# A change to a kernel

A Trainium2 kernel in raw Bass. Each change is traced through the code before it is run; then its result is given, and at the end why.

## The inputs

From the reference program:

~~~python
kernel_name = 'mk_audio_tower_d1_tok_audfeat1024_r4_a3ce44'
~~~

The reference program's inputs, by name, type and shape:

~~~text
x: float32 [64, 2, 4096]
L0_tok_W_embed: float32 [32, 2, 7]
L0_tok_b_embed: float32 [32]
L0_tok_W_proj: float32 [128, 512, 1]
L0_tok_b_proj: float32 [128]
L0_attn_W_in: float32 [256, 1024]
L0_attn_conv_w: float32 [512, 1, 4]
L0_attn_conv_b: float32 [512]
L0_attn_W_xproj: float32 [512, 33]
L0_attn_w_dt: float32 [512]
L0_attn_b_dt: float32 [512]
L0_attn_A_log: float32 [512, 16]
L0_attn_D_param: float32 [512]
L0_attn_W_out: float32 [512, 256]
L0_ffn_w_gate: float32 [256, 8]
L0_ffn_wi: float32 [8, 256, 512]
L0_ffn_wg: float32 [8, 256, 512]
L0_ffn_wo: float32 [8, 512, 256]
~~~

## The kernel

This version passes the check below. Parts that the changes do not touch are left out, as marked.

~~~python
from contextlib import ExitStack
import concourse.bass as bass
from concourse import mybir
ALU = mybir.AluOpType
ACT = mybir.ActivationFunctionType
AX_X = mybir.AxisListType.X
F32 = mybir.dt.float32
BF16 = mybir.dt.bfloat16
I32 = mybir.dt.int32
U32 = mybir.dt.uint32
P = 128
def audio_tower(nc, x, W_embed, b_embed, W_proj, b_proj, W_in, conv_w, conv_b, W_xproj, w_dt, b_dt, A_log,
                D_param, W_out, w_gate, wi, wg, wo, out):
    B, CI, L = x.shape
    CM, _, KW = W_embed.shape
    PAD = KW // 2
    T = W_proj.shape[0]
    DS = W_proj.shape[1] // CM
    C = L // DS
    WIN = DS + KW - 1
    KX = CI * WIN + 1
    DI = W_out.shape[0]
    NCH = DI // P
    NK = C // P
    S = A_log.shape[1]
    TAPS = conv_w.shape[2]
    R = 2 * S + 1
    E = w_gate.shape[1]
    H = wi.shape[2]
    NH = H // P
    GB = 4
    GT = GB * T
# ... lines 33 to 36 left out
    ROW = C + 2
    TOKENS = B * T
    REG = TOKENS + P
    NT = -(-(2 * TOKENS // P + E - 1) // 4) * 4
    MW = 2 * NK * H + NH * C
# ... lines 42 to 46 left out
    assert T == P and GT == 512 and C == 256 and NCH == 4 and G % 2 == 0 and S == 16 and H == 512
    rows_dram = nc.dram_tensor("expert_rows", [E * REG + P, ROW], F32).ap()
    ssm_dram = nc.dram_tensor("ssm_rows", [G, R, GT], F32).ap()
    h_dram = nc.dram_tensor("h_saved_rows", [G, P, GB * C], F32).ap()
    with ExitStack() as ctx:
        def sb(name, shape, dt=F32):
            return ctx.enter_context(nc.sbuf_tensor(name, shape, dt))
        def sem(name):
            return ctx.enter_context(nc.semaphore(name))
# ... lines 56 to 59 left out
        w_out_sb = sb("w_out_sb", [P, NCH, C])
# ... lines 61 to 64 left out
        w_eff = sb("w_eff", [KX, T])
# ... lines 66 to 77 left out
        tokf = sb("tokf", [P, GB])
# ... lines 79 to 88 left out
        soft = sb("soft", [P, NCH, GT])
        u = sb("u", [P, NCH, GT])
        z = sb("z", [P, NCH, GT])
        yz = sb("yz", [P, NCH, GT])
        hc = [sb(f"hc{i}", [P, 2, GT]) for i in range(2)]
        XI = T + TAPS - 1
# ... lines 95 to 97 left out
        hnew = sb("hnew", [P, GB, C])
        hres = sb("hres", [P, GB, C])
        xw = sb("xw", [P, GB, NK, KX])
        xn = sb("xn", [P, GB, C])
        xnt = sb("xnt", [P, NK, GT])
        h2 = sb("h2", [P, GB, C])
        xt = [hres[0:KX, 2 * m:2 * m + 2, :].rearrange("p b c -> p (b c)") for m in range(2)]
        row = sb("row", [P, GB, ROW])
        xn2t = xn[:, :, :].rearrange("p (k b) c -> p k (b c)", k=NK)
        total = sb("total", [P, 2, GB])
        squares = sb("squares", [P, 2, GB])
        veps = sb("veps", [P, 2, GB])
        rstd = sb("rstd", [P, 2, GB])
        negm = sb("negm", [P, 2, GB])
        shift = sb("shift", [P, 2, GB])
        lmax = sb("lmax", [P, GB])
        esum = sb("esum", [P, GB])
        einv = sb("einv", [P, GB])
        second = sb("second", [P, GB])
        esecond = sb("esecond", [P, GB])
# ... lines 118 to 123 stand in the diff
        wp_sb = z[:, 3, :]
        wpt = u[:, 0, :].rearrange("p (j t) -> p j t", j=NJ)
        ne = sb("ne", [1, E])
        ebase = sb("ebase", [P, E])
        jlim = sb("jlim", [1, TOKENS // P])
        tile_no = sb("tile_no", [1, NT])
        cmp1 = z[0:1, 0, 0:E * (TOKENS // P)].rearrange("p (e j) -> p e j", e=E)
        cmp2 = z[0:1, :, :].rearrange("p c t -> p (c t)")[:, 0:NT * E].rearrange("p (i e) -> p i e", e=E)
        cmp3 = u[0:1, :, :].rearrange("p c t -> p (c t)")[:, 0:NT * E].rearrange("p (i e) -> p i e", e=E)
        nt = sb("nt", [1, E])
        ones_e = sb("ones_e", [1, E])
        tend = sb("tend", [1, E])
        e_of, t_of, r_of, b_of = (hnew[0:1, i, 0:NT] for i in range(4))
        tab = sb("tab", [1, 2, NT + 4], I32)
        pad_at = sb("pad_at", [1, E], I32)
        pad_row = sb("pad_row", [P, ROW])
        XB = 4
        xg = [flat(delta[:, :, :])[:, i * ROW:(i + 1) * ROW] for i in range(XB)]
        xgt = [xnt[:, i, 0:C] for i in range(2)]
# ... lines 143 to 148 left out
        psum = ctx.enter_context(nc.psum_tensor("psum", [P, 8, 512], F32))
        dA = [psum[:, 2 * i:2 * i + 2, :] for i in range(2)]
        yacc = [psum[:, 4, :], psum[:, 7, :]]
        bank_a, bank_b = psum[:, 5, :], psum[:, 6, :]
        emb_pair = [bank_a, bank_b]
        ON_POOL = {12: flat(hres[:, :, :]), 15: flat(hnew[:, :, :]), 18: flat(yz[:, 2:4, :]), 21: flat(u[:, 0:2, :]),
                   23: flat(h2[:, :, :]), 26: flat(xn[:, :, :])}
# ... lines 156 to 165 left out
        def scratch(i):
            return bank_b[:, (2 + i) * GB * E:(3 + i) * GB * E].rearrange("p (b e) -> p b e", b=GB)
        r_ex, r_sub, r_key, r_rest, r_eq, r_pos = (scratch(i) for i in range(6))
        r_at = bank_b[:, 8 * GB * E:10 * GB * E].rearrange("p (k b e) -> p k b e", k=2, b=GB)
        r_slot = bank_b[:, 10 * GB * E:10 * GB * E + 2 * GB].rearrange("p (k b) -> p k b", k=2)
        pg = [psum[:, 0, :], psum[:, 1, :]]
        pu = [psum[:, 2, :], psum[:, 3, :]]
        py = [psum[:, 4, 0:C], psum[:, 5, 0:C]]
# ... lines 174 to 202 left out
        pow2 = sem("pow2")
# ... lines 204 to 213 left out
        z_free = sem("z_free")
# ... lines 215 to 229 left out
        delta_ready = sem("delta_ready")
# ... lines 231 to 238 left out
        gate_done = sem("gate_done")
        o_full = sem("o_full")
        h2_ready = sem("h2_ready")
        h2_stored = sem("h2_stored")
        row_ready = sem("row_ready")
        t_full = sem("t_full")
        xn2t_ready = sem("xn2t_ready")
        l_full = sem("l_full")
        lsub_ready = sem("lsub_ready")
        lexp_ready = sem("lexp_ready")
        second_exp = sem("second_exp")
        mask_ready = sem("mask_ready")
        n_full = sem("n_full")
# ... lines 252 to 257 stand in the diff
        padded = sem("padded")
        w_loaded = sem("w_loaded")
        tab_ready = sem("tab_ready")
        pad_ready = sem("pad_ready")
        tile_loaded = [sem(f"tile_loaded{i}") for i in range(XB)]
        xg_turned = sem("xg_turned")
        xgt_ready = sem("xgt_ready")
        meta_ready = sem("meta_ready")
        gate_full = sem("gate_full")
        up_full = sem("up_full")
        silu_ready = sem("silu_ready")
        act_ready = sem("act_ready")
# ... lines 270 to 288 left out
        def load_windows(eng, g, batches):
            for b in batches:
                def win(first_row, rows_, cut, width):
                    at0 = first_row * DS - PAD + cut
                    src = x[bass.ds(g * GB + b, 1), :, at0:at0 + width]
                    return bass.AP(tensor=src.tensor, offset=src.offset,
# ... lines 295 to 304 left out
        def _(sp):
# ... lines 306 to 308 left out
            for s in range(DS):
                j, q = s // SPC, s % SPC
                dst = band[q * CM:(q + 1) * CM, j, 0:CI * WIN].rearrange("p (c w) -> p c w", c=CI)[:, :, s:s + KW]
                sp.dma_start(dst, W_embed).then_inc(s_emb, 16)
# ... lines 313 to 320 left out
            def save_h(g):
                sp.wait_ge(emb_free, 2 * (g + 1))
                sp.dma_start(h_dram[bass.ds(g, 1), :, :].rearrange("a p c -> (a p) c"),
                             hnew[:, :, :].rearrange("p b c -> p (b c)")).then_inc(h_saved, 16)
            def load_hres(g, saves):
# ... lines 326 to 328 left out
                sp.dma_start(hres[:, :, :].rearrange("p b c -> p (b c)"),
                             h_dram[bass.ds(g, 1), :, :].rearrange("a p c -> (a p) c")).then_inc(hres_loaded, 16)
            def store_h2(g):
                sp.wait_ge(h2_ready, 2 * g + 2)
                sp.dma_start(out[bass.ds(g * GB, GB), :, :].rearrange("b o l -> o b l"), h2[:, :, :])\
                    .then_inc(h2_stored, 16)
            def spread(dst, g, first, count):
                src = ssm_dram[bass.ds(g, 1), first:first + count, :]
                return sp.dma_start(dst, bass.AP(tensor=src.tensor, offset=src.offset, ap=[[0, P], [1, count * GT]]))
            def share_ssm(g):
                sp.wait_ge(ssm_done, g + 1)
                sp.dma_start(ssm_dram[bass.ds(g, 1), :, :].rearrange("a r t -> (a r) t"), ssm_sb[:, :])\
# ... lines 341 to 361 left out
            sp.dma_start(rows_dram[E * REG:E * REG + P, :], pad_row[:, :]).then_inc(padded, 16)
# ... lines 363 to 397 left out
            for e in range(E):
                r = sp.value_load(pad_at[0:1, e:e + 1], min_val=0, max_val=E * REG)
                sp.dma_start(rows_dram[bass.ds(r, P), :], pad_row[:, :]).then_inc(padded, 16)
            sp.wait_ge(tab_ready, 1)
            sp.wait_ge(padded, 16 * (E + 1))
            sp.wait_ge(scattered, 16 * 2 * GB * G)
            def load_tile(i, k, first):
# ... lines 405 to 407 left out
                r = sp.value_load(tab[0:1, 1, bass.ds(i, 1)], min_val=0, max_val=E * REG)
                sp.dma_start(xg[k], rows_dram[bass.ds(r, P), :]).then_inc(tile_loaded[k], 16)
# ... lines 410 to 417 left out
        def _(pool):
# ... lines 419 to 426 left out
            for dst, src in ((cb, conv_b), (wdt, w_dt), (bdt, b_dt), (dpar, D_param)):
                pool.dma_start(dst[:, :], src.rearrange("(c p) -> p c", p=P), allow_slow_non_contiguous=True)\
# ... lines 429 to 431 left out
            pool.dma_start(w_out_sb[:, :, :], W_out.rearrange("(c p) n -> p c n", p=P)).then_inc(s_wts, 16)
# ... lines 433 to 441 left out
            pool.iota(tokf[:, :], pattern=[[P, GB]], base=0, channel_multiplier=1,
# ... lines 443 to 445 left out
            def rsqrt(g, which, ready, done):
                pool.wait_ge(ready, g + 1)
                pool.tensor_scalar(veps[:, which, :], squares[:, which, :], 1.0 / C, EPS, ALU.mult, ALU.add)\
                    .then_inc(pow_step[which], 1)
                pool.wait_ge(pow_step[which], 2 * g + 1)
                pool.tensor_tensor(rstd[:, which, :], veps[:, which, :], half[:, :], ALU.pow)\
                    .then_inc(pow_step[which], 1)
                pool.wait_ge(pow_step[which], 2 * g + 2)
                pool.tensor_tensor(shift[:, which, :], negm[:, which, :], rstd[:, which, :], ALU.mult)\
                    .then_inc(done, 1)
            def add_delta(g, c):
# ... lines 457 to 461 left out
                pool.tensor_tensor(delta[:, c, :], delta[:, c, :], soft[:, c, :], ALU.add).then_inc(delta_ready, 1)
            def make_u(g, par, c):
                pool.wait_ge(delta_ready, NCH * g + c + 1)
# ... lines 465 to 467 left out
                pool.tensor_tensor(u[:, c, :], delta[:, c, :], xc[par][:, c, :], ALU.mult).then_inc(u_ready, 1)
            def make_dbx(g, k):
# ... lines 470 to 475 left out
                if g == 0 and k == 0:
                    two = u[:, 0, :].rearrange("p (a t) -> p a t", a=1).broadcast_to([P, 2, GT])
                    pool.tensor_tensor(dBx[0][:, 0:2, :], two, b_rep[:, 0:2, :], ALU.mult).then_inc(dbx_first, 1)
                    pool.tensor_tensor(dBx[0][:, 2:4, :], two, b_rep[:, 2:4, :], ALU.mult).then_inc(dbx_ready, 1)
                    return
                rep = u[:, c, :].rearrange("p (a t) -> p a t", a=1).broadcast_to([P, QN, GT])
                pool.tensor_tensor(dBx[k % 2], rep, b_rep[:, q * QN:(q + 1) * QN, :], ALU.mult).then_inc(dbx_ready, 1)
            def first_row(g):
                pool.wait_ge(slot_ready, g + 1)
                pool.wait_ge(row_ready, g + 1)
                pool.tensor_copy(row[:, :, C:C + 1].bitcast(I32), tokf[:, :].rearrange("p (b a) -> p b a", a=1))\
                    .then_inc(tok_step, 1)
                pool.tensor_copy(row[:, :, C + 1:C + 2], einv[:, :].rearrange("p (b a) -> p b a", a=1))\
                    .then_inc(first_set, 1)
                pool.wait_ge(tok_step, g + 1)
                pool.tensor_scalar(tokf[:, :], tokf[:, :], float(GT), 1.0, ALU.add, ALU.mult)
            def second_row(g):
                pool.wait_ge(scattered, 16 * (2 * GB * g + GB))
                pool.wait_ge(second_exp, g + 1)
                pool.tensor_tensor(row[:, :, C + 1:C + 2], einv[:, :].rearrange("p (b a) -> p b a", a=1),
                                   esecond[:, :].rearrange("p (b a) -> p b a", a=1), ALU.mult).then_inc(second_set, 1)
            def times_c(g, k):
# ... lines 498 to 501 left out
                pool.tensor_tensor(ON_POOL[k], ON_POOL[k], flat(c_rep[:, 2 * j:2 * j + 2, :]), ALU.mult).then_inc(hc_pool, 1)
            def scatter(g, k, b0):
                if b0 == 0:
                    pool.wait_ge((first_set, second_set)[k], g + 1)
                for b in (b0, b0 + 1):
                    pool.indirect_dma_start(
                        out=rows_dram[:, :], out_offset=bass.IndirectOffsetOnAxis(ap=slot[:, k, b:b + 1], axis=0),
                        in_=row[:, b, :], in_offset=None).then_inc(scattered, 16)
            def step(g, par, first, second, more, last):
                add_delta(g, 0)
                make_u(g, par, 0)
                for k in range(UN):
# ... lines 514 to 518 left out
                        add_delta(g, c)
                        make_u(g, par, c)
                    if not second:
                        if k == 2:
                            first_row(g - 2)
                        if k in (2, 3):
                            scatter(g - 2, 0, 2 * (k - 2))
                        if k == 4:
                            second_row(g - 2)
                        if k in (4, 5):
                            scatter(g - 2, 1, 2 * (k - 4))
                    if k == 8 and not first:
# ... lines 531 to 547 stand in the diff
            pool.wait_ge(h2_stored, 16 * G)
            def add_tile(i, k, first):
                pool.wait_ge(y_ready, i + 1)
                if not first:
                    pool.wait_ge(added, 16 * i)
                pool.sem_inc(passed, 1)
                pool.indirect_dma_start(
                    out=out.rearrange("b o l -> (b o) l"),
                    out_offset=bass.IndirectOffsetOnAxis(ap=tok_id[k][:, 0:1], axis=0), in_=yt[k % 2],
                    in_offset=None, bounds_check=TOKENS - 1, oob_is_err=False, compute_op=ALU.add).then_inc(added, 16)
            for k in range(XB):
                add_tile(k, k, k == 0)
# ... lines 560 to 563 left out
        def _(actq):
# ... lines 565 to 567 left out
            actq.activation(wpt.rearrange("p j t -> p (j t)"), bank_a, ACT.Copy).then_inc(s_wptc, 1)
            actq.wait_ge(s_weff, 1)
            actq.activation(w_eff[:, :], bank_b[0:KX, 0:T], ACT.Copy).then_inc(s_weffc, 1)
            def evac_xt(g, m):
                actq.wait_ge(tx_full, 2 * g + m + 1)
                if m == 0:
                    ahead(actq, h2_ready, 2 * (g - 2))
                    ahead(actq, sum_done, HU * (g - 2) + nth_sum[12] + 1)
                nc.scalar.activation(xt[m], bank_a[0:KX, :], ACT.Copy).then_inc(tx_free, 1)
            def evac_h(g, m):
# ... lines 578 to 581 left out
                for b in (2 * m, 2 * m + 1):
                    last = nc.scalar.activation(hnew[:, b, :], bank_a[:, (b % 2) * C:(b % 2 + 1) * C], ACT.Identity,
                                                accum_out=total[:, 0, b:b + 1])
                last.then_inc(emb_free, 1)
            def total_h2(g, m):
                actq.wait_ge(h2_ready, 2 * g + m + 1)
# ... lines 588 to 590 left out
                for b in (2 * m, 2 * m + 1):
                    last = nc.scalar.activation(xn[:, b, :], h2[:, b, :], ACT.Identity,
                                                accum_out=total[:, 1, b:b + 1])
                last.then_inc(totalled, 1)
            def centre(g, which):
# ... lines 596 to 598 left out
                else:
                    actq.wait_ge(totalled, 2 * g + 2)
                    ahead(actq, pow2, g)
                nc.scalar.activation(negm[:, which, :], total[:, which, :], ACT.Copy, scale=-1.0 / C)\
                    .then_inc(centred[which], 1)
            def spread_of(g, which, part):
                actq.wait_ge(centred[which], g + 1)
                src = (hnew, h2)[which]
# ... lines 607 to 610 left out
                for b in (2 * part, 2 * part + 1):
                    last = nc.scalar.activation(xn[:, b, :], src[:, b, :], ACT.Square, bias=negm[:, which, b:b + 1],
# ... lines 613 to 619 left out
            def norm1(g, part):
# ... lines 621 to 625 left out
                for b in (2 * part, 2 * part + 1):
                    last = nc.scalar.activation(xn[:, b, :], hnew[:, b, :], ACT.Identity, scale=rstd[:, 0, b:b + 1],
                                                bias=shift[:, 0, b:b + 1])
                if part == 1:
                    last.then_inc(xn_ready, 1)
            def evac_xnt(g, k):
                actq.wait_ge(xnt_full, NK * g + k + 1)
                nc.scalar.activation(xnt[:, k, :], bank_a, ACT.Copy).then_inc(xnt_free, 1)
            def evac_xi(g, c, bank=bank_a):
                actq.wait_ge(xi_full, NCH * g + c + 1)
                ahead(actq, conv_full, NCH * g + c - 1)
                nc.scalar.activation(xi[c % 2][:, :, TAPS - 1:XI], bank.rearrange("p (b t) -> p b t", b=GB), ACT.Copy)\
                    .then_inc(xi_done, 1)
            def evac_conv(g, par, c, bank=bank_a):
# ... lines 640 to 643 left out
                nc.scalar.activation(xc[par][:, c, :], bank, ACT.Identity, bias=cb[:, c:c + 1]).then_inc(conv_done, 1)
            def conv_silu_first(c, bank):
                actq.wait_ge(conv_full, c + 1)
                done = xc_ready if c == NCH - 1 else xc_first
                nc.scalar.activation(xc[0][:, c, :], bank, ACT.Silu, bias=cb[:, c:c + 1]).then_inc(conv_done, 1)
                actq.wait_ge(conv_done, c + 1)
                actq.sem_inc(done, 1)
            def evac_ssm_first():
                actq.wait_ge(ssm_full, 1)
                nc.scalar.activation(ssm_sb[:, :], ssm_bank[0:R, :], ACT.Copy).then_inc(ssm_done, 1)
            def softplus_first():
                actq.wait_ge(draw_loaded, 16)
                nc.scalar.activation(soft[:, 0, :], draw[:, :], ACT.Abs, scale=wdt[:, 0:1], bias=bdt[:, 0:1])\
                    .then_inc(abs_first, 1)
                actq.wait_ge(abs_first, 1)
                nc.scalar.activation(soft[:, 0, :], soft[:, 0, :], ACT.Exp, scale=-1.0).then_inc(sexp_first, 1)
                actq.wait_ge(sexp_first, 1)
                nc.scalar.activation(soft[:, 0, :], soft[:, 0, :], ACT.Ln, bias=1.0).then_inc(ln_first, 1)
                softplus_relu(0, 0)
                evac_z(0, 0)
                for c in range(1, NCH):
                    nc.scalar.activation(soft[:, c, :], draw[:, :], ACT.Abs, scale=wdt[:, c:c + 1],
                                         bias=bdt[:, c:c + 1]).then_inc(abs_ready, 1)
            def softplus_exp_rest():
                actq.wait_ge(abs_ready, NCH - 1)
                nc.scalar.activation(soft[:, 1:, :], soft[:, 1:, :], ACT.Exp, scale=-1.0).then_inc(sexp_ready, 1)
            def softplus_ln_rest():
                actq.wait_ge(sexp_ready, 1)
                nc.scalar.activation(soft[:, 1:, :], soft[:, 1:, :], ACT.Ln, bias=1.0).then_inc(ln_ready, 1)
# ... lines 673 to 675 left out
            def evac_ssm(g):
                actq.wait_ge(ssm_full, g + 1)
                ahead(actq, ssm_stored, 16 * g)
                nc.scalar.activation(ssm_sb[:, :], bank_a[0:R, :], ACT.Copy).then_inc(ssm_done, 1)
            def softplus_abs(g, c):
                if c == 0:
                    actq.wait_ge(draw_loaded, 16 * (g + 1))
                    ahead(actq, delta_ready, NCH * g)
                nc.scalar.activation(soft[:, c, :], draw[:, :], ACT.Abs, scale=wdt[:, c:c + 1], bias=bdt[:, c:c + 1])\
                    .then_inc(abs_ready, 1)
            def softplus_exp(g):
                actq.wait_ge(abs_ready, NCH * (g + 1) - 1)
                nc.scalar.activation(soft[:, :, :], soft[:, :, :], ACT.Exp, scale=-1.0).then_inc(sexp_ready, 1)
            def softplus_ln(g):
                actq.wait_ge(sexp_ready, g + 1)
                nc.scalar.activation(soft[:, :, :], soft[:, :, :], ACT.Ln, bias=1.0).then_inc(ln_ready, 1)
            def softplus_relu(g, c):
                ahead(actq, u_ready, NCH * (g - 1) + c + 1)
                ahead(actq, dA_ready, HU * (g - 1) + HC * (c + 1))
                nc.scalar.activation(delta[:, c, :], draw[:, :], ACT.Relu, scale=wdt[:, c:c + 1], bias=bdt[:, c:c + 1])\
                    .then_inc(relu_ready, 1)
            def evac_z(g, c):
                actq.wait_ge(z_full, NCH * g + c + 1)
                ahead(actq, gate_done, NCH * (g - 1) + c + 1)
                nc.scalar.activation(z[:, c, :], bank_a, ACT.Copy).then_inc(z_free, 1)
            def silu_z(g):
                actq.wait_ge(z_free, NCH * (g + 1))
                nc.scalar.activation(z[:, :, :], z[:, :, :], ACT.Silu).then_inc(z_ready, 1)
            def exps(g, k):
                c, j = k // HC, k % HC
                if j == 0:
                    actq.wait_ge(delta_ready, NCH * g + c + 1)
# ... lines 708 to 713 left out
                dst = dA[k % 2]
                nc.scalar.activation(dst.rearrange("p i (b t) -> p (i b) t", b=GB)[:, :, 0:1],
                                     zeros[:, :].rearrange("p (b a) -> p b a", a=1), ACT.Copy)
                for i in range(2):
                    n = 2 * j + i
                    o = dst[:, i, :].rearrange("p (b t) -> p b t", b=GB)[:, :, 1:T]
                    d = delta[:, c, :].rearrange("p (b t) -> p b t", b=GB)[:, :, 1:T]
                    last = nc.scalar.activation(o, d, ACT.Exp, scale=a_neg[:, c, n:n + 1])
                last.then_inc(dA_ready, 1)
            def norm2(g, part):
                if part == 0:
                    actq.wait_ge(pow2, g + 1)
                    ahead(actq, scattered, 16 * 2 * GB * g)
                for b in (2 * part, 2 * part + 1):
                    last = nc.scalar.activation(row[:, b, 0:C], h2[:, b, :], ACT.Identity, scale=rstd[:, 1, b:b + 1],
                                                bias=shift[:, 1, b:b + 1])
                if part == 1:
                    last.then_inc(row_ready, 1)
            def evac_xn2t(g, k):
# ... lines 733 to 738 stand in the diff
            def second_gate(g):
                actq.wait_ge(dv, ROUTER * g + 7)
                ahead(actq, second_set, g)
                nc.scalar.activation(esecond[:, :], second[:, :], ACT.Exp).then_inc(second_exp, 1)
            def front():
                for m in range(2):
                    evac_xt(0, m)
                for m in range(2):
                    evac_h(0, m)
                stats(0, 0)
                actq.wait_ge(s_par, 16 * N_PAR)
# ... lines 750 to 766 left out
            def step(g, par, first, second, more, last):
                for k in range(HU):
# ... lines 769 to 791 left out
                    if not first:
# ... lines 793 to 803 left out
                        if k in (16, 17):
                            norm2(g - 1, k - 16)
# ... lines 806 to 827 left out
                            softplus_exp(g + 1)
                        if k == 28:
                            softplus_ln(g + 1)
                        if k in (26, 29):
                            softplus_relu(g + 1, (26, 29).index(k))
                        if k in (29, 31):
                            evac_z(g + 1, (k - 29) // 2)
                    if more and k in (30, 31):
                        spread_of(g + 2, 0, k - 30)
            def tail(g):
                total_h2(g, 0)
                total_h2(g, 1)
# ... lines 840 to 850 stand in the diff
            actq.wait_ge(s_diag, N_DIAG + 1)
            exps(0, 0)
            softplus_exp_rest()
            evac_z(0, 1)
            steps(step, tail)
            def evac_x(i, k):
                actq.wait_ge(xg_turned, i + 1)
                if not (isinstance(i, int) and i < 2):
                    actq.wait_ge(up_full, i - 1)
                nc.scalar.activation(xgt[k % 2], px[:, 0:C], ACT.Copy).then_inc(xgt_ready, 1)
            def silu(i, k):
                actq.wait_ge(gate_full, i + 1)
# ... lines 863 to 865 left out
            def weigh(i, k):
# ... lines 867 to 870 left out
                nc.scalar.activation(yt[k % 2], py[k % 2], ACT.Copy, scale=tok_w[k][:, 0:1]).then_inc(y_ready, 1)
# ... lines 872 to 885 left out
        def _(dve):
# ... lines 887 to 899 left out
            dve.memset(pad_row[:, C:C + 1].bitcast(I32), TOKENS).then_inc(s_set, 1)
            def scan(g, k):
# ... lines 902 to 907 left out
                src = flat(dBx[(k // 2) % 2][:, 2 * (k % 2):2 * (k % 2) + 2, :])
# ... lines 909 to 913 left out
                nc.vector.tensor_tensor_scan(out_, h, src, 0.0, ALU.mult, ALU.add).then_inc(scan_done, 1)
            def state_free(g, k):
                if k == 12:
                    if g == 0:
                        dve.wait_ge(emb_free, 4)
                    else:
                        dve.wait_ge(h2_ready, 2 * g)
# ... lines 921 to 923 left out
                if k == 18:
                    ahead(dve, o_full, 2 * g)
                if k == 21:
                    dve.wait_ge(dbx_ready, UN * g + 2 * NQ)
                if k == 23:
                    ahead(dve, row_ready, g)
# ... lines 930 to 933 left out
            def times_c(g, k):
# ... lines 935 to 938 left out
                if k < HC and (k % 2 == 0 or k - 1 in ON_POOL):
                    dve.wait_ge(c_loaded[k // 2], 16 * (g + 1))
                if n >= 2:
                    dve.wait_ge(sum_done, HU * g + nth_sum[OWN[n - 2]] + 1)
                else:
                    ahead(dve, sum_done, HU * (g - 1) + nth_sum[OWN[NOWN + n - 2]] + 1)
                nc.vector.tensor_tensor(flat(hc[n % 2][:, :, :]), flat(dA[k % 2]), flat(c_rep[:, 2 * j:2 * j + 2, :]),
                                        ALU.mult).then_inc(hc_ready, 1)
            def gate_y(g, c):
                dve.wait_ge(sum_done, HU * g + LAST_SUM[c] + 1)
                if c == 0:
# ... lines 950 to 956 stand in the diff
                    ahead(dve, h2_stored, 16 * g)
# ... lines 958 to 964 stand in the diff
                return ap.rearrange("p (b a) -> p b a", a=1).broadcast_to([P, GB, E])
            def router_max(g):
                dve.wait_ge(l_full, g + 1)
                logits = bank_b[:, 0:GB * E].rearrange("p (b e) -> p b e", b=GB)
                nc.vector.tensor_reduce(lmax[:, :], logits, AX_X, ALU.max).then_inc(dv, 1)
            def router_sub(g):
                after(g, 1)
                logits = bank_b[:, 0:GB * E].rearrange("p (b e) -> p b e", b=GB)
                nc.vector.tensor_tensor(r_sub, logits, bc(lmax[:, :]), ALU.subtract).then_inc(lsub_ready, 1)
            def first_keys(g):
                dve.wait_ge(lexp_ready, g + 1)
                nc.vector.scalar_tensor_tensor(out=r_key, in0=r_sub, scalar=0.0, in1=key_w[:, :, :],
                                               op0=ALU.is_ge, op1=ALU.mult).then_inc(dv, 1)
# ... lines 978 to 983 left out
            def without_first(g):
                after(g, 4)
                nc.vector.scalar_tensor_tensor(out=r_rest, in0=oh[:, 0, :, :], scalar=-1.0e30, in1=r_sub,
                                               op0=ALU.mult, op1=ALU.add).then_inc(dv, 1)
            def exp_sum(g):
                nc.vector.tensor_reduce(esum[:, :], r_ex, AX_X, ALU.add).then_inc(dv, 1)
            def second_max(g):
                after(g, 5)
                ahead(dve, second_exp, g)
                nc.vector.tensor_reduce(second[:, :], r_rest, AX_X, ALU.max).then_inc(dv, 1)
            def exp_inverse(g):
                after(g, 6)
                ahead(dve, second_set, g)
                nc.vector.reciprocal(einv[:, :], esum[:, :]).then_inc(dv, 1)
# ... lines 998 to 1000 left out
            def second_keys(g):
                after(g, 9)
                nc.vector.tensor_tensor(r_key, r_eq, key_w[:, :, :], ALU.mult).then_inc(dv, 1)
            def positions(g):
                dve.wait_ge(n_full, g + 1)
                earlier = bank_b[:, 0:GB * E].rearrange("p (b e) -> p b e", b=GB)
                cb_ = counts[:, :].rearrange("p (a e) -> p a e", a=1).broadcast_to([P, GB, E])
                nc.vector.tensor_tensor(r_pos, earlier, cb_, ALU.add).then_inc(dv, 1)
            def new_counts(g):
                after(g, 12)
                nc.vector.tensor_tensor(counts[:, :], bank_b[:, GB * E:(GB + 1) * E], counts[:, :], ALU.add)\
                    .then_inc(dv, 1)
            def chosen_positions(g):
                after(g, 13)
                for k in range(2):
                    last = nc.vector.tensor_tensor(r_at[:, k, :, :], r_pos, oh[:, k, :, :], ALU.mult)
                last.then_inc(dv, 1)
            def slots(g):
                after(g, 14)
                nc.vector.tensor_reduce(r_slot, r_at, AX_X, ALU.add).then_inc(dv, 1)
            def slots_out(g):
                after(g, 15)
                nc.vector.tensor_copy(slot[:, :, :], r_slot).then_inc(slot_ready, 1)
            def front():
# ... lines 1025 to 1027 left out
                for c in range(NCH):
                    for k in range(TAPS):
                        dve.tensor_scalar(diag_cw[:, c, k, :], ident[:, :], cw[:, c, k:k + 1], None, ALU.mult)\
                            .then_inc(s_diag, 1)
                dve.wait_ge(s_aexp, 1)
                dve.tensor_scalar(a_neg[:, :, :], a_neg[:, :, :], -1.0, None, ALU.mult)
                for c in range(NCH):
                    dve.tensor_scalar(diag_d[:, c, :], ident[:, :], dpar[:, c:c + 1], None, ALU.mult).then_inc(s_diag, 1)
                dve.wait_ge(s_diag, N_DIAG + 1)
            def step(g, par, first, second, more, last):
                for k in range(HU):
# ... lines 1039 to 1048 left out
                    if not first:
                        if k == 4:
                            residual(g - 1, 0)
                        if k == 9:
                            residual(g - 1, 1)
# ... lines 1054 to 1064 left out
                        if k == 30:
                            one_hot(g - 1, 11, 1, mask_ready)
# ... lines 1067 to 1077 left out
                        if k == 29:
                            largest_key(g - 1, 10)
                    if not second:
                        if k == 0:
                            new_counts(g - 2)
                            chosen_positions(g - 2)
                        if k == 1:
                            slots_out(g - 2)
            def tail(g):
                positions(g - 1)
                new_counts(g - 1)
                chosen_positions(g - 1)
# ... lines 1090 to 1097 stand in the diff
                largest_key(g, 2)
                one_hot(g, 3, 0, dv)
                without_first(g)
                exp_sum(g)
                second_max(g)
                exp_inverse(g)
                second_equal(g)
                second_keys(g)
                largest_key(g, 10)
                one_hot(g, 11, 1, mask_ready)
                positions(g)
                new_counts(g)
                chosen_positions(g)
                slots(g)
                slots_out(g)
            front()
            steps(step, tail)
            base = ROUTER * G
            dve.wait_ge(slot_ready, G)
            nc.vector.tensor_copy(pad_at[:, :], counts[0:1, :]).then_inc(pad_ready, 1)
            nc.vector.tensor_tensor(ne[:, :], counts[0:1, :], ebase[0:1, :], ALU.subtract).then_inc(dv, 1)
            dve.wait_ge(dv, base + 1)
            J = TOKENS // P
            ne_b = ne[:, :].rearrange("p (e a) -> p e a", a=1).broadcast_to([1, E, J])
            jl_b = jlim[:, :].rearrange("p (a j) -> p a j", a=1).broadcast_to([1, E, J])
            nc.vector.tensor_tensor(cmp1, ne_b, jl_b, ALU.is_gt).then_inc(dv, 1)
            dve.wait_ge(dv, base + 2)
            nc.vector.tensor_reduce(nt[:, :], cmp1, AX_X, ALU.add).then_inc(dv, 1)
            dve.wait_ge(dv, base + 3)
            nc.vector.tensor_tensor_scan(tend[:, :], ones_e[:, :], nt[:, :], 0.0, ALU.mult, ALU.add).then_inc(dv, 1)
# ... lines 1128 to 1133 left out
            nc.vector.tensor_reduce(e_of, cmp2, AX_X, ALU.add).then_inc(dv, 1)
            nc.vector.tensor_tensor(cmp3, cmp2, nt_b, ALU.mult).then_inc(dv, 1)
            dve.wait_ge(dv, base + 7)
            nc.vector.tensor_reduce(t_of, cmp3, AX_X, ALU.add).then_inc(dv, 1)
            dve.wait_ge(dv, base + 8)
            nc.vector.tensor_tensor(r_of, tile_no[:, :], t_of, ALU.subtract).then_inc(dv, 1)
            nc.vector.tensor_scalar(b_of, e_of, float(REG), None, ALU.mult).then_inc(dv, 1)
            dve.wait_ge(dv, base + 10)
            nc.vector.scalar_tensor_tensor(out=r_of, in0=r_of, scalar=float(P), in1=b_of,
                                           op0=ALU.mult, op1=ALU.add).then_inc(dv, 1)
# ... lines 1144 to 1148 left out
            def meta(i, k):
# ... lines 1150 to 1152 left out
                nc.vector.tensor_copy(tok_id[k][:, :], xg[k][:, C:C + 1].bitcast(U32))
                nc.vector.tensor_copy(tok_w[k][:, :], xg[k][:, C + 1:C + 2]).then_inc(meta_ready, 1)
            def gated(i, k):
# ... lines 1156 to 1159 left out
                nc.vector.tensor_tensor(act[k % 2], pu[k % 2], sg[k % 2], ALU.mult).then_inc(act_ready, 1)
# ... lines 1161 to 1177 left out
        def _(pe):
# ... lines 1179 to 1181 left out
            for j in range(NJ):
                last = nc.tensor.transpose(bank_a[:, j * T:(j + 1) * T], wp_sb[:, j * P:(j + 1) * P], ident[:, :])
            last.then_inc(s_wpt, 1)
            pe.wait_ge(s_wptc, 1)
            for j in range(NJ):
                nc.tensor.matmul(bank_b[0:KX, 0:T], band[:, j, :], wpt[:, j, :], start=(j == 0), stop=False)
            nc.tensor.matmul(bank_b[0:KX, 0:T], e_last, bp_row, start=False, stop=True).then_inc(s_weff, 1)
            pe.wait_ge(s_weffc, 1)
            def turn_x(g, m):
# ... lines 1191 to 1196 left out
                for q in range(4):
                    b, k = 2 * m + q // 2, q % 2
                    last = nc.tensor.transpose(bank_a[0:KX, q * P:(q + 1) * P], xw[:, b, k, :], ident[:, :])
                last.then_inc(tx_full, 1)
            def embed(g, m):
# ... lines 1202 to 1204 left out
                nc.tensor.matmul(bank_a, w_eff[:, :], xt[m], start=True, stop=True).then_inc(emb_full, 1)
            def turn_xn(g, k):
                if k == 0:
                    pe.wait_ge(xn_ready, g + 1)
                    ahead(pe, z_free, NCH * g)
                else:
                    pe.wait_ge(xnt_free, NK * g + 1)
                for b in range(GB):
                    last = nc.tensor.transpose(bank_a[:, b * T:(b + 1) * T], xn[:, b, k * P:(k + 1) * P], ident[:, :])
                last.then_inc(xnt_full, 1)
            def project(c, dst=bank_a):
                for k in range(NK):
                    last = nc.tensor.matmul(dst, w_in_sb[:, k, c * P:(c + 1) * P], xnt[:, k, :],
# ... lines 1218 to 1231 left out
            def conv(g, c, part, bank=bank_a):
                if part == 0:
                    pe.wait_ge(xi_done, NCH * g + c + 1)
                dst = bank.rearrange("p (b t) -> p b t", b=GB)
                for k in (2 * part, 2 * part + 1):
                    last = nc.tensor.matmul(dst, diag_cw[:, c, k, :], xi[c % 2][:, :, k:k + T], start=(k == 0),
# ... lines 1238 to 1240 left out
            def x_ssm(g, par):
                pe.wait_ge(xc_ready, g + 1)
                for c in range(NCH):
                    last = nc.tensor.matmul(bank_a[0:R, :], w_x[:, c, :], xc[par][:, c, :],
# ... lines 1245 to 1257 left out
            def project_z(g, c, embedded):
# ... lines 1259 to 1261 left out
                else:
                    pe.wait_ge(z_free, NCH * g + c)
                project(NCH + c).then_inc(z_full, 1)
            def skip(g, par, c):
                ahead(pe, gate_done, NCH * g + c - 1)
                nc.tensor.matmul(yacc[c % 2], diag_d[:, c, :], xc[par][:, c, :], start=True, stop=False).then_inc(skip_done, 1)
            def add_state(g, k):
# ... lines 1269 to 1275 left out
                for i in range(2):
                    last = nc.tensor.matmul(yacc[c % 2], ident[:, :], state[:, i, :], start=False,
                                            stop=(nth_sum[k] == LAST_SUM[c] and i == 1))
                last.then_inc(sum_done, 1)
            def project_out(g, m, b):
                if m == 0 and b == 0:
                    pe.wait_ge(gate_done, NCH * (g + 1))
                    ahead(pe, slot_ready, g)
                if m == 1 and b == 0:
                    pe.wait_ge(h2_ready, 2 * g + 1)
                t0 = (2 * m + b) * T
                for c in range(NCH):
                    last = nc.tensor.matmul(bank_b[:, b * C:(b + 1) * C], yz[:, c, t0:t0 + T], w_out_sb[:, c, :],
# ... lines 1289 to 1302 stand in the diff
                pe.wait_ge(xn2t_ready, NK * (g + 1))
                for b in range(GB):
                    for k in range(NK):
                        last = nc.tensor.matmul(bank_b[:, b * E:(b + 1) * E], xn2t[:, k, b * T:(b + 1) * T],
                                                w_gate_sb[:, k, :], start=(k == 0), stop=(k == NK - 1))
                last.then_inc(l_full, 1)
            def count(g):
                pe.wait_ge(lsub_ready, g + 1)
                pe.wait_ge(mask_ready, g + 1)
                for b in range(GB + 1):
                    dst = bank_b[:, b * E:(b + 1) * E]
                    parts = [(below, oh[:, k, b, :]) for k in range(2) if b < GB]
                    parts += [(ones_bf, oh[:, k, b0, :]) for b0 in range(b) for k in range(2)]
                    for n, (left, right) in enumerate(parts):
                        last = nc.tensor.matmul(dst, left[:, :], right, start=(n == 0), stop=(n == len(parts) - 1))
# ... lines 1318 to 1343 left out
            def step(g, par, first, second, more, last):
                for k in range(HU):
                    if k in (0, 1) and not (first and k == 0):
                        project_z(g, 2 + k, 0)
                    if k in (2, 3, 5, 7) and not first:
                        project_out(g - 1, (0, 0, 1, 1)[(2, 3, 5, 7).index(k)], (2, 3, 5, 7).index(k) % 2)
# ... lines 1350 to 1359 left out
                            x_ssm(g + 1, 1 - par)
                        if k in (29, 30):
                            project_z(g + 1, k - 29, 2 * min(g + 3, G))
                    if not first:
                        if k in (19, 21):
                            turn_row(g - 1, (k - 19) // 2)
                        if k == 23:
                            router(g - 1)
                        if k == 31:
                            count(g - 1)
                    if more:
                        if k in (22, 23):
# ... lines 1372 to 1377 stand in the diff
                        add_state(g, k)
                    if k in DONE_WITH:
# ... lines 1380 to 1389 stand in the diff
            pe.wait_ge(s_diag, N_DIAG + 1)
            steps(step, tail)
            pe.wait_ge(tab_ready, 1)
            pe.wait_ge(w_loaded, 16 * 3 * E)
            def turn_tile(i, k):
                pe.wait_ge(tile_loaded[k], (16 * (i // XB + 1)) if isinstance(i, int) else (i - k) * (16 // XB) + 16)
                if not (isinstance(i, int) and i < 1):
                    pe.wait_ge(xgt_ready, i)
                for q in range(NK):
                    last = nc.tensor.transpose(px[:, q * P:(q + 1) * P], xg[k][:, q * P:(q + 1) * P], ident[:, :])
                last.then_inc(xg_turned, 1)
            def hidden(i, k, e, base, dst, done):
                for q in range(NK):
                    w = w_moe[:, bass.ds(e, 1), base + q * H:base + (q + 1) * H].rearrange("p a h -> p (a h)")
                    last = nc.tensor.matmul(dst[k % 2], xgt[k % 2][:, q * P:(q + 1) * P], w,
# ... lines 1405 to 1413 left out
            def down(i, k, e):
# ... lines 1415 to 1417 left out
                for q in range(NH):
                    w = w_moe[:, bass.ds(e, 1), 2 * NK * H + q * C:2 * NK * H + (q + 1) * C]\
# ... lines 1420 to 1423 left out
            def expert(i):
                return pe.value_load(tab[0:1, 0, bass.ds(i, 1)], min_val=0, max_val=E - 1)
# ... lines 1426 to 1469 left out
~~~

## The check

Each version is built for the chip and then run in the instruction-level simulator with its race detector on. The run must end, and the outputs must be finite and agree with the reference within bounds. A version can fail by a data race, a semaphore race, a deadlock, NaN or inf, wrong values, a read of memory that it has not written, or a refusal by the build. The simulator fills memory that was never written with NaN and refuses most reads of bytes that still belong to an earlier tile. The race detector takes semaphore waits and drains, with what follows from them, as order. Queue order serves between TensorE's matmuls and transposes, except in the row-tile case below; on another engine it does not order a compute instruction's write after an earlier compute instruction's read, whatever the distance. It also counts as data races, when nothing orders them, two engines on one PSUM bank and 32-partition quadrant, reads included; two matmuls from different row tiles of one tiling mode into one bank and quadrant; and two Pool instructions in which different Q7 cores both read or both write the same 16 partitions, the cores being counted from each operand's start partition. A wait on an engine's compute instruction covers its earlier compute instructions. Most reads of SBUF or PSUM bytes last written under another tensor's name are refused, padding included.

## Change 1, to the kernel above

~~~diff
--- before.py
+++ after.py
@@ -118,6 +118,7 @@
         kmax = sb("kmax", [P, GB])
         oh = sb("oh", [P, 2, GB, E], BF16)
         slot = sb("slot", [P, 2, GB], U32)
+        row2 = soft[:, :, :].rearrange("p c t -> p (c t)")[:, 0:GB * ROW].rearrange("p (b c) -> p b c", b=GB)
         band = z[:, 0, 0:NJ * KX].rearrange("p (j k) -> p j k", j=NJ)
         e_last = z[0:1, 1, 0:KX]
         bp_row = z[0:1, 2, 0:T]
@@ -252,6 +253,8 @@
         slot_ready = sem("slot_ready")
         scattered = sem("scattered")
         second_set = sem("second_set")
+        row_copied = sem("row_copied")
+        last_set = sem("last_set")
         first_set = sem("first_set")
         tok_step = sem("tok_step")
         dv = sem("dv")
@@ -531,17 +534,35 @@
                         rsqrt(g - 1, 1, stat2, pow2)
                     if k in (7, 9, 10, 12, 13, 14):
                         times_c(g, {7: 12, 9: 15, 10: 18, 12: 21, 13: 23, 14: 26}[k])
-            def scatter_group(g):
-                first_row(g)
-                scatter(g, 0, 0)
-                scatter(g, 0, 2)
-                second_row(g)
-                scatter(g, 1, 0)
-                scatter(g, 1, 2)
+            def scatter_last(g):
+                pool.wait_ge(row_ready, g + 1)
+                pool.wait_ge(mask_ready, g + 1)
+                weight = einv[:, :].rearrange("p (b a) -> p b a", a=1)
+                pool.tensor_copy(row2[:, :, C:C + 1].bitcast(I32), tokf[:, :].rearrange("p (b a) -> p b a", a=1))\
+                    .then_inc(last_set, 1)
+                pool.tensor_copy(row2[:, :, C + 1:C + 2], weight).then_inc(last_set, 1)
+                pool.wait_ge(row_copied, 1)
+                pool.wait_ge(second_exp, g + 1)
+                pool.tensor_copy(row[:, :, C:C + 1].bitcast(I32), tokf[:, :].rearrange("p (b a) -> p b a", a=1))\
+                    .then_inc(last_set, 1)
+                pool.tensor_tensor(row[:, :, C + 1:C + 2], weight, esecond[:, :].rearrange("p (b a) -> p b a", a=1),
+                                   ALU.mult).then_inc(last_set, 1)
+                pool.wait_ge(last_set, 4)
+                pool.wait_ge(slot_ready, g + 1)
+                for k, src in ((0, row2), (1, row)):
+                    for b in range(GB):
+                        pool.indirect_dma_start(
+                            out=rows_dram[:, :], out_offset=bass.IndirectOffsetOnAxis(ap=slot[:, k, b:b + 1], axis=0),
+                            in_=src[:, b, :], in_offset=None).then_inc(scattered, 16)
             def tail(g):
-                scatter_group(g - 1)
+                first_row(g - 1)
+                scatter(g - 1, 0, 0)
+                scatter(g - 1, 0, 2)
                 rsqrt(g, 1, stat2, pow2)
-                scatter_group(g)
+                second_row(g - 1)
+                scatter(g - 1, 1, 0)
+                scatter(g - 1, 1, 2)
+                scatter_last(g)
             pool.wait_ge(s_const, 9)
             rsqrt(0, 0, stat1, pow1)
             steps(step, tail)
@@ -733,6 +754,17 @@
                 actq.wait_ge(t_full, NK * g + k + 1)
                 actq.wait_ge(sum_done, HU * g + nth_sum[26] + 1)
                 nc.scalar.activation(xn2t[:, k, :], bank_b, ACT.Copy).then_inc(xn2t_ready, 1)
+            def norm2_last(g):
+                actq.wait_ge(pow2, g + 1)
+                actq.wait_ge(delta_ready, NCH * (g + 1))
+                for b in range(GB):
+                    last = nc.scalar.activation(row2[:, b, 0:C], h2[:, b, :], ACT.Identity, scale=rstd[:, 1, b:b + 1],
+                                                bias=shift[:, 1, b:b + 1])
+                last.then_inc(row_ready, 1)
+            def copy_rows(g):
+                actq.wait_ge(row_ready, g + 1)
+                actq.wait_ge(scattered, 16 * 2 * GB * g)
+                nc.scalar.activation(row[:, :, 0:C], row2[:, :, 0:C], ACT.Copy).then_inc(row_copied, 1)
             def router_exp(g):
                 actq.wait_ge(lsub_ready, g + 1)
                 nc.scalar.activation(r_ex, r_sub, ACT.Exp).then_inc(lexp_ready, 1)
@@ -840,11 +872,11 @@
                 centre(g, 1)
                 spread_of(g, 1, 0)
                 spread_of(g, 1, 1)
-                norm2(g, 0)
-                norm2(g, 1)
+                norm2_last(g)
                 evac_xn2t(g, 0)
                 evac_xn2t(g, 1)
                 router_exp(g)
+                copy_rows(g)
                 second_gate(g)
             actq.wait_ge(s_zero, 2)
             front()
@@ -950,7 +982,7 @@
                     dve.wait_ge(z_ready, g + 1)
                     ahead(dve, o_full, 2 * g)
                 nc.vector.tensor_tensor(yz[:, c, :], yacc[c % 2], z[:, c, :], ALU.mult).then_inc(gate_done, 1)
-            def residual(g, m):
+            def residual(g, m, bank=bank_b):
                 dve.wait_ge(o_full, 2 * g + m + 1)
                 if m == 0:
                     dve.wait_ge(hres_loaded, 16 * (g + 1))
@@ -958,7 +990,7 @@
                     ahead(dve, row_ready, g)
                 dst = h2[:, 2 * m:2 * m + 2, :].rearrange("p b c -> p (b c)")
                 src = hres[:, 2 * m:2 * m + 2, :].rearrange("p b c -> p (b c)")
-                nc.vector.tensor_tensor(dst, bank_b, src, ALU.add).then_inc(h2_ready, 1)
+                nc.vector.tensor_tensor(dst, bank, src, ALU.add).then_inc(h2_ready, 1)
             def after(g, k):
                 dve.wait_ge(dv, ROUTER * g + k)
             def bc(ap):
@@ -1090,8 +1122,8 @@
                 slots(g - 1)
                 slots_out(g - 1)
                 gate_y(g, NCH - 1)
-                residual(g, 0)
-                residual(g, 1)
+                residual(g, 0, bank_a)
+                residual(g, 1, yacc[0])
                 router_max(g)
                 router_sub(g)
                 first_keys(g)
@@ -1289,14 +1321,28 @@
                                             start=(c == 0), stop=(c == NCH - 1))
                 if b == 1:
                     last.then_inc(o_full, 1)
-            def turn_row(g, k):
+            def project_out_last(g, m, chunks):
+                bank = (bank_a, yacc[0])[m]
+                if chunks[0] == 0:
+                    pe.wait_ge(gate_done, NCH * g + len(chunks))
+                    pe.wait_ge(z_free, NCH * (g + 1))
+                else:
+                    pe.wait_ge(gate_done, NCH * (g + 1))
+                for b in range(2):
+                    t0 = (2 * m + b) * T
+                    for c in chunks:
+                        last = nc.tensor.matmul(bank[:, b * C:(b + 1) * C], yz[:, c, t0:t0 + T], w_out_sb[:, c, :],
+                                                start=(c == 0 and b == 0), stop=(c == NCH - 1 and b == 1))
+                if chunks[-1] == NCH - 1:
+                    last.then_inc(o_full, 1)
+            def turn_row(g, k, src=row):
                 if k == 0:
                     pe.wait_ge(row_ready, g + 1)
                     pe.wait_ge(h2_ready, 2 * g + 2)
                 else:
                     pe.wait_ge(xn2t_ready, NK * g + k)
                 for b in range(GB):
-                    last = nc.tensor.transpose(bank_b[:, b * T:(b + 1) * T], row[:, b, k * P:(k + 1) * P],
+                    last = nc.tensor.transpose(bank_b[:, b * T:(b + 1) * T], src[:, b, k * P:(k + 1) * P],
                                                ident[:, :])
                 last.then_inc(t_full, 1)
             def router(g):
@@ -1372,6 +1418,8 @@
                             turn_x(g + 2, k - 22)
                         if k in (24, 25):
                             embed(g + 2, k - 24)
+                    if last and k in (30, 31):
+                        project_out_last(g, k - 30, (0, 1, 2))
                     if k % HC == 0:
                         skip(g, par, k // HC)
                     if k not in ON_POOL:
@@ -1380,10 +1428,10 @@
                         add_state(g, DONE_WITH[k])
             def tail(g):
                 for m in range(2):
-                    for b in range(2):
-                        project_out(g, m, b)
-                turn_row(g, 0)
-                turn_row(g, 1)
+                    project_out_last(g, m, (NCH - 1,))
+                pe.wait_ge(slot_ready, g)
+                turn_row(g, 0, row2)
+                turn_row(g, 1, row2)
                 router(g)
                 count(g)
             front()
~~~

### Trace

1. Hunks in order.
- `row2`: view of `soft`, 4*258 = 1032 of 2048 columns.
- New semaphores `row_copied` and `last_set`.
- Pool: `scatter_group` goes. `tail` becomes first_row(g-1), scatter k=0, rsqrt(g), second_row(g-1), scatter k=1, then `scatter_last(g)` from `row2` and `row`. Touches `tokf`, `einv`, `esecond`, `slot`, `scattered`.
- ACT: `norm2_last` writes `row2`; `copy_rows` copies it to `row`; the tail calls them in place of `norm2`.
- DVE: `residual` takes a bank; the tail uses bank 5 and bank 4.
- PE: `project_out_last` into banks 5 and 4, in steps k=30 and 31 and in the tail; `turn_row` takes `src`; new wait `slot_ready` >= g.

2. Does `row2` overwrite live `soft`? Pool reads `soft[:, c, :]` in `add_delta`, which increments `delta_ready`. `norm2_last` has `actq.wait_ge(delta_ready, NCH * (g + 1))`, all four chunks. Pool's writes of columns C and C+1 come after `row_ready` g+1. The transposes read columns 0..255 only, and those are written by `norm2_last` under the same tensor. The scattered 258 columns are filled by ACT, then by the two `last_set` copies. This closes.

3. PSUM, new banks. At k=30, bank_a is taken after `z_free` >= 4(g+1), past the last z evacuation; the printed g+1 and g+2 users of bank_a have no group left. At k=31, yacc[0] is taken after `gate_done` >= 4g+3, so `gate_y(g, 2)` has read it; c=3 uses yacc[1], bank 7. Start flags: b=0,c=0 starts and clears the bank's bits; b=1,c=0 has start False and finds clear bits, so it overwrites, which the Trainium skill's PSUM page gives as a valid idiom for disjoint columns. In the tail c=3 adds to both halves. The two `o_full` increments come from the tail, m=0 then m=1, and `residual(g, 0, bank_a)` waits 2g+1 while PE writes bank 4. No collision.

4. Can PE at k=30 hang on `gate_done` 4g+3? It needs the last sum of c=2 issued before k=30. k=23 belongs to Pool, and `DONE_WITH` and the DVE position of `gate_y(g, 2)` are in lines left out. This cannot be settled; Pool issues that product at its k=13 (about 26 in half steps), which is consistent with a sum before 30.

5. bank_b at `turn_row(g, 0, row2)`: DVE read it last in `slots_out(g-1)`, which increments `slot_ready` to g; PE waits `slot_ready` >= g. The earlier `router_exp` read is covered by `lexp_ready` into DVE. Closed.

6. `tokf`: first_row(g-1) updates it without an increment. rsqrt(g) follows on Pool with awaited `pow_step` values, which cover the earlier update, before `scatter_last` reads it. Its value is then GT*g, right for the last group. `einv` for group g: `mask_ready` g+1 is raised by DVE after `exp_inverse(g)`. The old `einv` is protected by `ahead(dve, second_set, g)`, since second_row(g-1) is the last reader.

7. `row` in the last group: `copy_rows` waits `scattered` >= 16*8*g, so the g-1 DMAs are finished reading. Pool waits `row_copied`, then `second_exp`, and writes columns C and C+1, again after those DMAs. `last_set` reaches 4 only when all four Pool writes are done. Closed.

8. The removed `norm2` calls carried a wait: `ahead(actq, scattered, 16 * 2 * GB * g)`. What else did it protect? The scatter DMAs of group g-1 also read `slot[:, k, b:b + 1]` as offsets. DVE rewrites that buffer in `slots_out(g)`: `nc.vector.tensor_copy(slot[:, :, :], r_slot)`, after only `after(g, 15)`, a DVE count. In the old tail the order ran: scattered 8g DMAs, norm2(g), `row_ready` g+1, turn_row, `l_full`, router on DVE, slots_out(g).

9. The same chain in the new tail, with G=4 as an example and g=3. Pool issues scatter(2, 0, ...), rsqrt(3) raises `pow2` to 4, then second_row(2), then scatter(2, 1, 0) and scatter(2, 1, 2). ACT `norm2_last(3)` waits `pow2` >= 4 and `delta_ready` >= 16. Both precede the k=1 scatters on Pool. `row_ready` reaches 4; PE transposes `row2`, `xn2t_ready`, `l_full`; DVE starts the router. None of it has seen `scattered` reach 96.

10. Could a later wait restore the order? DVE waits, one by one:
- `l_full`: PE after `row_ready`, `h2_ready`, `xn2t_ready`, `slot_ready` 3. None follows the k=1 scatter.
- `lexp_ready`: `router_exp` stands before `copy_rows` on ACT, so it does not carry that wait.
- `second_exp` in `second_max(g)` is value g, raised for group 2 already.
- `second_set` >= 3 in `exp_inverse(3)`: raised by second_row(2), itself after `scattered` >= 16*(16+4) = 320 (in 16-unit counts, 20 DMAs). This covers the k=0 DMAs of group 2, but the k=1 DMAs, numbers 21 to 24, are issued after it.
- `n_full`: `count(3)` waits `lsub_ready` and `mask_ready`, both DVE.
- `dv` is raised in every printed place by DVE.
The wait for all g-1 DMAs is now in `copy_rows`; it leads to `row_copied`, to Pool only, and to `second_gate`, whose new `second_exp` value is awaited by Pool only. DVE never hears of it. Step 9's count correction: 24 DMAs give `scattered` 384, not 96.

11. So slots_out(g), a write of all of `slot`, is unordered against reads of `slot[:, 1, 0..3]` by the g-1 k=1 indirect DMAs. Even if the offsets were read when Pool generates descriptors, that issue is unordered with DVE too. The steady loop still uses `norm2`, so the fault is only in the tail. Lines of `largest_key`, `one_hot` and `second_equal` are left out and could hide a wait on `scattered`; their visible semaphores are `dv` and `mask_ready`.

12. Weighing. Values, banks and `row2` close; the k=30 wait cannot be checked fully. The lost edge from the scatters to `slots_out(g)` is visible on printed lines and does not depend on timing for a detector that uses waits as order. In practice the DMAs may land first, but the detector should report `slot` as a write against an unfinished DMA read. The forecast is a data race on `slot` in the tail.

Verdict before the run: it fails with a data race (chance of passing: 14 in 100).

### Result

The version failed with a data race.

~~~text
RaceCondition: Single-core race (core 0)
WRITE(slot) without proper synchronization with prior op READ(slot) that updates scattered to 1872, but this WRITE only waited on scattered >= 1856.
Prior Instruction I-3090 :  PL DMACopy out=[dt.float32@expert_rows_set:[[258, 66688], [1, 258]]] in=[dt.float32@row_set:[[1032, 128], [1, 258]], dt.uint32@slot_set+4:[[8, 128], [1, 1]], R[Pool_last_index_3088]] queue=qPoolDynamic mode=Copy oob_is_err=True cce_op=AluOpType.bypass single_packet=False ant_dge_precooked=False  update:S[scattered]+=16
Current Instruction I-11253 : DVE TensorCopy wait:S[dv]>=240 out=[dt.uint32@slot_set:[[8, 128], [1, 8]]] in=[dt.float32@psum_set+3392:[[4096, 128], [1, 8]]]  update:S[slot_ready]++1
~~~

## Trying a fix

Step 11 found it. With g = 15, `dv` >= 240 is `slots_out(g)`; 1856 is `second_row(14)`'s wait, 1872 the first k=1 scatter, reading `slot` at +4. DVE needs `scattered` >= 16 * 2 * GB * g before the tail's `slots_out(g)`, the only place that lost it.

~~~diff
--- before.py
+++ after.py
@@ -1142,4 +1142,5 @@
                 chosen_positions(g)
                 slots(g)
+                dve.wait_ge(scattered, 16 * 2 * GB * g)
                 slots_out(g)
             front()
~~~

The wait for 1920 covers all 120 DMAs of the groups before the last. Pool issues them without needing the last `slots_out`, so no cycle arises; `scatter_last` adds to `scattered` only after `slot_ready` g + 1, so no uncounted increment races. `copy_rows` already guards `row`. The remaining risk is a hidden fault: the `gate_done` wait at k=30, or a left-out user of `soft`. The printed orders close, so a pass is likely. Chance of passing: 85 in 100.

The patched version passed the check.

The run confirms the lost order and that no further fault shows in the simulator; the patched version was not run on a chip. The patch cures the fault by holding the rewrite of `slot` behind the scatters that read it. It gives up the overlap of the last `slots_out`, and of the DVE work behind it, with the previous group's k = 1 scatters. The new banks, `row2` and the early projection stay.

## Why change 1 failed

The deciding rule comes from the check: semaphore waits and what follows from them are order. The Trainium skill's DMA page agrees that only the full completion count shows a DMA finished. Before the change the wait in tail `norm2(g, 0)` reached DVE through `row_ready`, the transposes and `l_full`. On a chip nothing holds the DVE write behind Pool's descriptor generation either, so wrong scatter rows are possible (not run).

The trace in hindsight. Step 8 found the lost wait and step 10 decided the case: "This covers the k=0 DMAs of group 2, but the k=1 DMAs, numbers 21 to 24, are issued after it." A value in step 9 is false: "None of it has seen `scattered` reach 96". For its g = 3 the value is 16*8*3 = 384, as step 10 corrected. The result settles step 11's doubt: no left-out line supplies the wait. Step 4 rested on left-out lines; the patched version keeps that early projection, and it neither hangs nor races in the simulator. The example G = 4 was assumed; the message fits a last group of g = 15.

To carry over. When a tail routine replaces one that held a wait, list every buffer that wait protected, including the offset tensor of an indirect DMA, and follow it to each engine that rewrites one. Moving the wait to another instruction helps, besides its own engine, only the engines whose later waits lead back to that instruction or to a later one on its engine, directly or through another engine.
